# Rotary causal attention followed by expert-routed attention over eight batches

A Trainium2 kernel in raw Bass, and a series of changes to it. Each change is traced through the code, then its result is given.

The kernel lists the work of each phase in `PHASES` as items, and every engine walks the same lists through `run`, taking only the items that are its own. A causal phase issues 20 score units for each of four head pairs and places side jobs between them that prepare the next pair or batch; a routed phase issues 64 for each of two groups of four heads, with side jobs between them as well. The tensor engine writes scores and jobs into six `ring` banks of PSUM, the scalar engine exponentiates into six slots of `probs`, the vector engine does maxima, norms and scaling, and the pool engine does sums, rotations and low parts. Order comes from counting semaphores: `Count.after` gives the count once an item of the phase is done, and falls back to the phase's starting count when the phase has no such item.

## The inputs

The reference program's inputs, by name, type and shape:

~~~text
L0_attn_x: float32 [8, 1024, 128]
L0_attn_Wq: float32 [512, 128]
L0_attn_Wk: float32 [512, 128]
L0_attn_Wv: float32 [512, 128]
L0_attn_Wo: float32 [128, 512]
L0_ffn_router_prob: float32 [4, 256, 4]
L0_ffn_norm_w: float32 [128]
L0_ffn_norm_b: float32 [128]
L0_ffn_q_w: float32 [128, 128]
L0_ffn_q_b: float32 [128]
L0_ffn_k_w: float32 [128, 128]
L0_ffn_k_b: float32 [128]
L0_ffn_v_w: float32 [128, 128]
L0_ffn_v_b: float32 [128]
L0_ffn_o_w: float32 [128, 128]
L0_ffn_o_b: float32 [128]
~~~

## The kernel

This version passes the check below. Parts that the changes do not touch are left out, as marked.

~~~python
from contextlib import ExitStack
import concourse.bass as bass
from concourse import mybir
F32 = mybir.dt.float32
F32R = mybir.dt.float32r
BF16 = mybir.dt.bfloat16
ALU = mybir.AluOpType
ACT = mybir.ActivationFunctionType
AX_X = mybir.AxisListType.X
P = 128
B, T, E = 8, 1024, 128
H1, D1 = 8, 64
H2, D2 = 8, 16
EXPERTS = 4
NT = T // P
QT = 512
PAIRS, GROUPS = H1 // 2, H2 // 4
SCALE1, SCALE2 = D1 ** -0.5, E ** -0.5
EPS = 1e-5
NB, NP = 6, 6
NG = 3
UP, UG = 20, 64
SEL = 96
BIGNEG = -3.0e38
def width(t):
    return E >> (t * P // (T // EXPERTS))
def causal_units(qt):
    k = qt * 4
    return [[(kb, 0, 0)] for kb in range(k + 1)] + [[(k + 1, P, 0)], [(k + 2, 2 * P, 0), (k + 3, 3 * P, 2 * P)]]
# ... lines 30 to 32 left out
def unit_width(blocks):
    kb, q0, c0 = blocks[-1]
    return c0 + QT - q0
def staged(jobs, ahead):
    out = [("stage", j) for j in jobs[:ahead]]
    for n, j in enumerate(jobs):
        out += [j] + [("stage", k) for k in jobs[n + ahead:n + ahead + 1]]
    return out
def merged(a, b):
    out, k = [], 0
    for n, j in enumerate(a):
        out.append(j)
        while k * len(a) < len(b) * (n + 1):
            out.append(b[k])
            k += 1
    return out
def prep_pair(p):
    stacks = staged([("stk1", p, h, w, c) for h in range(2) for w in "qk" for c in range(2)], NG)
    maxima = [[("max1", p, h, qb, c) for qb in range(NT) for c in range(2) if c == 0 or qb >= 4]
              + [("dg1", p, h, 0)] for h in range(2)]
    cut = stacks.index(("stk1", p, 0, "k", 1)) + 1
    return stacks[:cut] + merged(maxima[0], stacks[cut:]) + merged(maxima[1], rotate(p + 1))
def rotate(p):
    return [("qk", p, t2) for t2 in range(4)] if p < PAIRS else []
def prep_group(g):
    stacks = staged([("stk2", g, h, w, c) for h in range(4) for w in "qk" for c in range(2)], 4)
    cuts = [stacks.index(("stk2", g, h, "k", 1)) + 1 for h in range(4)]
    jobs = stacks[:cuts[0]]
    for h in range(4):
        maxima = [("max2", g, h, qb, c) for qb in range(NT) for c in range(2)]
        for n, k in enumerate({2: [0, 1], 3: [2]}.get(h, [])):
            maxima[9 * n:9 * n] = [("dg2", g, k)]
            maxima[9 * n + 4:9 * n + 4] = [("inj2", g, k, 0)]
            maxima[9 * n + 6:9 * n + 6] = [("inj2", g, k, 1)]
        jobs += merged(maxima, stacks[cuts[h]:cuts[h + 1]] if h < 3 else []) + [("neg2", g, h)]
    return jobs + [("dg2", g, 3), ("inj2", g, 3, 0), ("inj2", g, 3, 1)]
def norm_in_halves(n):
    return [(k, n, c) for k in ("stats", "norm") for c in range(2)]
TAKE_IN = norm_in_halves("x") + [("y0T", c) for c in range(2)]
VALUES = [("V", t) for t in range(NT)]
PROJECT = [("oproj", c) for c in range(2)] + norm_in_halves("proj")
MIDDLE = ([("x1", c) for c in range(2)] + norm_in_halves("y") + norm_in_halves("xn")
          + [("xnT", c) for c in range(2)] + [("proj2", t) for t in range(NT)])
TRANSPOSE_OUT = [("o2T", c, g) for c in range(2) for g in range(2)]
FINISH = ([("aoT", c) for c in range(2)] + [("resid", c) for c in range(2)] + [("fproj", c) for c in range(2)]
          + norm_in_halves("f") + [("add", c) for c in range(2)])
STORE = [("store", c) for c in range(2)]
COST = {"stage": 0.05, "qk": 2.0, "stk1": 1.0, "stk2": 0.8, "max1": 0.6, "max2": 0.6, "dg1": 0.9, "dg2": 1.3, "neg2": 0.4,
        "inj2": 0.8, "sum1": 0.9, "recip": 0.9, "repeat": 1.0, "scale": 0.7, "stats": 1.2, "norm": 0.8, "oproj": 3.6, "V": 0.9,
        "proj2": 0.7, "o2T": 0.8, "aoT": 0.5, "y0T": 0.5, "xnT": 0.5, "resid": 1.6, "fproj": 1.0, "add": 0.6,
        "x1": 0.6, "store": 0.0, "loadA": 0.0, "loadB": 0.0}
def beside(side, jobs, first, slots):
    total, spent = sum(COST[j[0]] for j in jobs), 0.0
    for j in jobs:
        side.setdefault(first + min(slots - 1, int(spent * slots / total)), []).append(j)
        spent += COST[j[0]]
def divide(p, qt):
    return [("sum1", p, qt)] + [("recip", p, qt, n) for n in range(2)] + [("repeat", p, qt), ("scale", p, qt)]
def causal_phase(finish, middle):
    side = {}
    for p in range(PAIRS):
        for h in range(2):
            side.setdefault(UP * p + 1, []).append(("dg1", p, h, 1))
        if p:
            beside(side, divide(p - 1, 1), UP * p + 3, QT0_UNITS - 2)
    if finish:
        beside(side, TRANSPOSE_OUT + [("loadB",), ("loadA",)] + FINISH + STORE, 1, UP)
    else:
        side.setdefault(0, [])[:0] = [("loadB",), ("loadA",)] if middle else [("loadA",)]
    if middle:
        beside(side, MIDDLE, UP + 4, 2 * UP - 6)
    for p in range(PAIRS):
        beside(side, divide(p, 0), UP * p + QT0_UNITS + 3, UP - QT0_UNITS - 3)
        beside(side, prep_pair(p + 1) if p + 1 < PAIRS else prep_group(0) if middle else [], UP * p, UP)
    items = []
    assert all(j[0] != "dg2" for u in range(UP * (PAIRS - 1) + QT0_UNITS - 1) for j in side.get(u, []))
    for u in range(UP * PAIRS):
        items.append(("unit1", u))
        if u % 2 and u >= 3:
            items.append(("pv1", u - 3))
        items += side.get(u, [])
    return items + [("pv1", UP * PAIRS - 2)]
def routed_phase(causal_before):
    side = {}
    if causal_before:
        beside(side, divide(PAIRS - 1, 1), 0, 5)
        beside(side, TAKE_IN, 5, UG // 2)
    beside(side, prep_group(1), 0, UG)
    if causal_before:
        beside(side, rotate(0), UG - 8, 8)
        beside(side, VALUES + PROJECT, UG, UG - 4)
        beside(side, prep_pair(0), UG, UG)
    side.setdefault(UG - 2, []).append(("oev", 0, 0))
    side.setdefault(UG + 2, []).append(("oev", 0, 1))
    side.setdefault(2 * UG - 2, []).append(("oev", 1, 0))
    items = []
    for u in range(UG * GROUPS):
        items.append(("unit2", u))
        if u % 4 == 1 and u >= 5:
            items.append(("pv2", u - 5))
        items += side.get(u, [])
    return items + [("pv2", UG * GROUPS - 4), ("oev", 1, 1)]
PHASES = {
    "first": [("x1_free",), ("loadA",)] + TAKE_IN + rotate(0) + VALUES + prep_pair(0),
    "causal0": causal_phase(False, False),
    "second": divide(PAIRS - 1, 1) + PROJECT + TAKE_IN + rotate(0) + VALUES + prep_pair(0),
    "causal1": causal_phase(False, True),
    "routed0": routed_phase(True),
    "causal": causal_phase(True, True),
    "routed": routed_phase(True),
    "last": TRANSPOSE_OUT + [("loadB",)] + FINISH + STORE + MIDDLE + prep_group(0),
    "routed_last": routed_phase(False) + TRANSPOSE_OUT + FINISH + STORE,
}
LINKS = {"stats": 3, "dg1": 2, "neg2": 1, "o2T": 1, "resid": 1}
ACT_FREES = ("y0T", "V", "xnT", "aoT", "oproj", "stk1", "stk2", "sum1", "repeat", "inj2")
PE_JOBS = ("qk", "max1", "max2", "proj2", "o2T", "fproj") + ACT_FREES
def key1(item):
    return item[0] == "stk1" and item[3] == "k"
def act_frees(item):
    return item[0] in ACT_FREES and not key1(item)
def increments(item):
    k = item[0]
    if k == "unit1":
        qt, blocks, _ = UNITS1[item[1] % UP]
        adds = {0: 0, 1: 2 - qt}.get(blocks[0][0], len(blocks))
        return {"s_ready": 1, "exp_done": 1, **({"sum_done": adds} if adds else {})}
    if k == "unit2":
        return {"s_ready": 1, "exp_done": 1}
    if k in ("pv1", "pv2"):
        return {"pv_done": 2 if k == "pv1" else 4}
# ... lines 163 to 187 left out
SEMS = ("s_ready", "exp_done", "sum_done", "pv_done", "m_ready", "evac_done", "vec_done", "rope_done",
        "link", "xa_loaded", "xb_loaded", "out_stored", "stage_done", "pow_done", "low_done")
TOTAL = {n: {s: sum(increments(i).get(s, 0) for i in items) for s in SEMS} for n, items in PHASES.items()}
AFTER = {}
# ... lines 192 to 197 left out
class Count:
    def __init__(self, phase, before, loop=None):
        self.phase, self.before, self.loop = phase, before, loop
    def plus(self, sem, k):
        v = sum(TOTAL[n][sem] for n in self.before) + k
        if self.loop is not None:
            v = self.loop * (TOTAL["causal"][sem] + TOTAL["routed"][sem]) + v
        return v
    def start(self, sem):
        return self.plus(sem, 0)
    def after(self, sem, item):
        return self.plus(sem, AFTER.get((self.phase, sem, item), 0))
    def known(self, sem, item):
        return (self.phase, sem, item) in AFTER
BANKED = {n: [i for i in items if i[0] in PE_JOBS + ("unit1", "unit2")] for n, items in PHASES.items()}
BANK_AT = {n: {i: k for k, i in enumerate(items)} for n, items in BANKED.items()}
STACKS = {n: [i for i in items if i[0] in ("stk1", "stk2")] for n, items in PHASES.items()}
ROPES = {n: [i for i in items if i[0] == "qk"] for n, items in PHASES.items()}
def causal_routed_kernel(nc, x, wqk, wv, wo, w2, ow, bias2, o_b, norm_w, norm_b, rope_c, rope_s,
                         ident_in, mask_in, out):
    with ExitStack() as ctx:
        def sb(name, shape, dt=F32):
            return ctx.enter_context(nc.sbuf_tensor(name, shape, dt))
        def bank(name):
            return ctx.enter_context(nc.psum_tensor(name, [P, QT], F32))
# ... lines 223 to 273 left out
        ring = [bank(f"ring{n}") for n in range(NB)]
        O = [bank(f"attn{n}") for n in range(2)]
        sems = {n: ctx.enter_context(nc.semaphore(n)) for n in SEMS}
        s_ready, exp_done, sum_done, pv_done = (sems[n] for n in SEMS[:4])
        m_ready, evac_done, vec_done, rope_done = (sems[n] for n in SEMS[4:8])
        link, xa_loaded, xb_loaded, out_stored, stage_done, pow_done, low_done = (sems[n] for n in SEMS[8:])
        w_loaded = ctx.enter_context(nc.semaphore("w_loaded"))
        const_done = ctx.enter_context(nc.semaphore("const_done"))
        vec_consts = ctx.enter_context(nc.semaphore("vec_consts"))
        def pair_ops(p, h):
            s = stk[:, p % 2]
            return s[:, 3 * h], s[:, 3 * h + 1], s[:, 3 * h + 2]
        def group_ops(g, h):
            s = stk[:, g % 2]
            return s[:, h], s[:, 4 + h]
        def bank_of(c, item):
            return ring[BANK_AT[c.phase][item] % NB]
        def stage_tile(c, item):
            if item[0] == "stk2":
                return stage2[:, "qk".index(item[3]), item[4]]
            return stage[:, STACKS[c.phase].index(item) % NG]
        WEIGHTS = 12
        def run(eng, phase):
            done = []
            for name, b1, b2 in (("first", 0, None), ("causal0", 0, None), ("second", 1, None),
                                 ("causal1", 1, 0), ("routed0", 1, 0)):
                phase(Count(name, list(done)), b1, b2)
                done.append(name)
            with eng.Fori(2, B) as i:
                before = list(done)
                phase(Count("causal", before, i - 2), i, i - 1)
                phase(Count("routed", before + ["causal"], i - 2), i, i - 1)
            done += ["causal", "routed"] * (B - 2)
            for name in ("last", "routed_last"):
                phase(Count(name, list(done)), None, B - 1)
                done.append(name)
            return done
        block = ctx.enter_context(nc.Block())
        @block.sync
        def _(sp):
            sp.dma_start(ident[:], ident_in).then_inc(out_stored, 16)
            for dst, src in ((wv_sb, wv), (w2_sb, w2), (ow_sb, ow)):
                sp.dma_start(dst[:], src).then_inc(w_loaded, 16)
            sp.dma_start(stage[:, 0, 0, :], mask_in).then_inc(w_loaded, 16)
            sp.dma_start(wqk_sb[:], wqk.rearrange("e (p n) -> e p n", p=PAIRS)).then_inc(w_loaded, 16)
            sp.dma_start(wo_sb[:], wo.rearrange("(p r) n -> r p n", r=P)).then_inc(w_loaded, 16)
            sp.dma_start(cos_sb[:], rope_c.rearrange("(t p) d -> p t d", p=P)).then_inc(w_loaded, 16)
            sp.dma_start(sin_sb[:], rope_s.rearrange("(t p) d -> p t d", p=P)).then_inc(w_loaded, 16)
            for dst, src in ((bias2_bc, bias2), (ob_bc, o_b)):
# ... lines 323 to 326 left out
            ov = out.rearrange("(b t p) e -> b p t e", b=B, p=P)
            def phase(c, b1, b2):
                for item in PHASES[c.phase]:
                    if item[0] in ("loadA", "loadB"):
                        sp.wait_ge(m_ready, c.after("m_ready", TRANSPOSE_OUT[-1]))
                    if item[0] == "loadA":
                        b = 0 if c.phase == "first" else (b1 + 1) % B
                        sp.dma_start(xa[:], xv[b]).then_inc(xa_loaded, 16)
                    if item[0] == "loadB":
                        sp.dma_start(xb[:], xv[b2]).then_inc(xb_loaded, 16)
                    if item[0] == "store":
                        half = item[1]
                        b = b2 if c.phase == "routed_last" else b2 - 1
                        sp.wait_ge(vec_done, c.after("vec_done", ("add", half)))
                        sp.dma_start(ov[b][:, 4 * half:4 * half + 4], x1[:, 4 * half:4 * half + 4, :])\
                            .then_inc(out_stored, 16)
# ... lines 343 to 345 left out
        def _(pe):
            mm = nc.tensor.matmul
            def transpose4(dst, src_of):
                for t in range(4):
                    last = nc.tensor.transpose(dst[:, t * P:(t + 1) * P], src_of(t), ident[:])
                return last
            def free_bank(c, item):
                n = BANK_AT[c.phase][item]
                if n >= NB:
                    old = BANKED[c.phase][n - NB]
                    if old[0] in ("unit1", "unit2"):
                        pe.wait_ge(exp_done, c.after("exp_done", old))
                    elif act_frees(old):
                        pe.wait_ge(evac_done, c.after("evac_done", old))
                    else:
                        pe.wait_ge(vec_done, c.after("vec_done", old))
                return ring[n % NB]
            def unit1(c, item):
                u = item[1]
                p, (qt, blocks, h) = u // UP, UNITS1[u % UP]
                s = free_bank(c, item)
                q_op, k_hi, k_lo = pair_ops(p, h)
                pe.wait_ge(vec_done, c.after("vec_done", ("dg1", p, h, qt)))
                for kb, q0, c0 in blocks:
                    n = QT - q0
# ... lines 371 to 376 left out
                    if diagonal:
                        last = mm(s[:, c0:c0 + P], identb[:], maskt[:], start=False, stop=True,
                                  skip_group_check=True)
                last.then_inc(s_ready, 1)
            def pv1(c, item):
                u0 = item[1]
                p, (qt, blocks, _) = u0 // UP, UNITS1[u0 % UP]
                pe.wait_ge(exp_done, c.after("exp_done", ("unit1", u0 + 1)))
                if blocks[0][0] == 0:
                    before = ("scale", p - 1, qt)
# ... lines 387 to 397 left out
            def unit2(c, item):
                u = item[1]
                g, kb, qt, h = u // UG, u % UG // 8, u % 8 // 4, u % 4
                s = free_bank(c, item)
                if kb == 0:
                    pe.wait_ge(evac_done, c.after("evac_done", ("inj2", g, h, 1)))
                q_op, k_op = group_ops(g, h)
                mm(s[:, :], k_op[:, kb * P:(kb + 1) * P], q_op[:, qt * QT:(qt + 1) * QT],
                   start=True, stop=True).then_inc(s_ready, 1)
            def pv2(c, item):
                u0 = item[1]
                g, kb, qt = u0 // UG, u0 % UG // 8, u0 % 8 // 4
                pe.wait_ge(exp_done, c.after("exp_done", ("unit2", u0 + 3)))
                if kb == 0 and not g and qt:
                    pe.wait_ge(vec_done, c.after("vec_done", ("scale", PAIRS - 1, 1)))
                if kb == 0 and g:
                    pe.wait_ge(evac_done, c.after("evac_done", ("oev", g - 1, qt)))
# ... lines 415 to 419 left out
            def job(c, item):
                k = item[0]
                m = free_bank(c, item)
                if k == "y0T":
                    pe.wait_ge(vec_done, c.after("vec_done", ("norm", "x", item[1])))
                    last = transpose4(m, lambda t: xa[:, 4 * item[1] + t, :])
                if k == "V":
# ... lines 427 to 437 left out
                if k in ("stk1", "stk2"):
                    done, name = (stage_done, "stage_done") if key1(item) else (low_done, "low_done")
                    pe.wait_ge(done, c.after(name, ("stage", item)))
                    last = transpose4(m, lambda t: stage_tile(c, item)[:, t, :])
                if k == "max1":
                    _, p, h, qb, half = item
                    q_op, k_hi, _ = pair_ops(p, h)
                    pe.wait_ge(vec_done, c.after("vec_done", ("stk1", p, h, "k", 1)))
                    end = min((qb + 1) * P, (half + 1) * QT)
                    w = end - half * QT
# ... lines 448 to 453 left out
                if k == "sum1":
                    _, p, qt = item
                    u = UP * p + (QT0_UNITS if qt == 0 else UP) - 1
                    pe.wait_ge(sum_done, c.after("sum_done", ("unit1", u)))
                    for n in range(4):
                        h, c0 = n // 2, n % 2 * QT // 2
                        last = mm(m[32 * n:32 * n + 32, 0:QT // 2], ones_r[:, 0:32].bitcast(F32),
                                  acc[:, qt, h, c0:c0 + QT // 2], start=True, stop=True, skip_group_check=True)
                if k == "repeat":
                    _, p, qt = item
                    pe.wait_ge(vec_done, c.after("vec_done", ("recip", p, qt, 1)))
                    for n in range(4):
                        h, c0 = n // 2, n % 2 * QT // 2
# ... lines 467 to 470 left out
                if k == "max2":
                    _, g, h, qb, half = item
                    q_op, k_op = group_ops(g, h)
                    pe.wait_ge(evac_done, c.after("evac_done", ("stk2", g, h, "k", 1)))
                    last = mm(m[:, :], q_op[:, qb * P:(qb + 1) * P], k_op[:, half * QT:(half + 1) * QT],
                              start=True, stop=True)
                if k == "inj2":
                    _, g, h, qt = item
                    pe.wait_ge(vec_done, c.after("vec_done", ("dg2", g, h)))
                    last = mm(m[:, :], sel_r[:], dg[:, 2 * qt, :], start=True, stop=True)
                if k == "oproj":
                    pe.wait_ge(vec_done, c.after("vec_done", ("scale", PAIRS - 1, 1)))
                    for t in range(4):
                        q0 = (4 * item[1] + t) * P
# ... lines 485 to 487 left out
                if k == "xnT":
                    pe.wait_ge(vec_done, c.after("vec_done", ("norm", "xn", item[1])))
                    last = transpose4(m, lambda t: xn[:, 4 * item[1] + t, :])
                if k == "proj2":
# ... lines 492 to 509 left out
                last.then_inc(m_ready, 1)
            def phase(c, b1, b2):
                pe.wait_ge(exp_done, c.start("exp_done"))
                pe.wait_ge(vec_done, c.start("vec_done"))
                pe.wait_ge(evac_done, c.start("evac_done"))
                for item in PHASES[c.phase]:
                    if item[0] == "unit1":
                        unit1(c, item)
                    elif item[0] == "unit2":
                        unit2(c, item)
                    elif item[0] == "pv1":
                        pv1(c, item)
                    elif item[0] == "pv2":
                        pv2(c, item)
                    elif item[0] in PE_JOBS:
                        job(c, item)
# ... lines 526 to 530 left out
        def wait_for_source(eng, c, item):
            _, b, h, w, half = item
            if item[0] == "stk1":
                eng.wait_ge(rope_done, c.after("rope_done", ("qk", b, 2 * half + 1)))
            else:
                eng.wait_ge(vec_done, c.after("vec_done", ("proj2", 4 * half + 3)))
# ... lines 537 to 550 left out
        def _(act):
            def unit(c, item):
                k, u = item
                w = QT if k == "unit2" else unit_width(UNITS1[u % UP][1])
                act.wait_ge(s_ready, c.after("s_ready", item))
                if u >= NP:
                    if k == "unit1":
                        act.wait_ge(pv_done, c.after("pv_done", ("pv1", (u - NP) // 2 * 2)))
                        first = UNITS1[(u - NP) % UP][1][0][0] == 0
                        act.wait_ge(sum_done, c.after("sum_done", ("unit1", u - NP + 2 * first)))
                    else:
                        act.wait_ge(pv_done, c.after("pv_done", ("pv2", (u - NP) // 4 * 4)))
                nc.scalar.activation(probs[:, u % NP, 0:w], bank_of(c, item)[:, 0:w], ACT.Exp,
                                     scale=SCALE1 if k == "unit1" else SCALE2).then_inc(exp_done, 1)
            def copy_to_stage(c, item):
                n = STACKS[c.phase].index(item[1])
                ahead = NG if item[1][0] == "stk1" else 4
                if n >= ahead:
                    act.wait_ge(m_ready, c.after("m_ready", STACKS[c.phase][n - ahead]))
                else:
                    act.wait_ge(m_ready, c.start("m_ready"))
                wait_for_source(act, c, item[1])
                src, hi, _ = staging(c, item[1])
                if key1(item[1]):
                    hi = stage_tile(c, item[1]).rearrange("p t (r d) -> p t r d", r=2)
                nc.scalar.copy(hi, src).then_inc(stage_done, 1)
            def job(c, item):
                k = item[0]
                if k == "oev":
                    _, g, qt = item
                    act.wait_ge(pv_done, c.after("pv_done", ("pv2", UG * g + UG - 8 + 4 * qt)))
                    if g == 0 and c.known("m_ready", ("y0T", 1)):
                        act.wait_ge(m_ready, c.after("m_ready", ("y0T", 1)))
# ... lines 584 to 613 left out
                else:
                    nc.scalar.copy(dst, m[:, :]).then_inc(evac_done, 1)
            def phase(c, b1, b2):
                act.wait_ge(vec_done, c.start("vec_done"))
                act.wait_ge(pv_done, c.start("pv_done"))
                act.wait_ge(sum_done, c.start("sum_done"))
                for item in PHASES[c.phase]:
                    if item[0] in ("unit1", "unit2"):
                        unit(c, item)
                    elif item[0] == "stage":
                        copy_to_stage(c, item)
                    elif "evac_done" in increments(item):
                        job(c, item)
# ... lines 627 to 632 left out
        def _(pool):
            def unit1(c, item):
                u = item[1]
                p, (qt, blocks, h) = u // UP, UNITS1[u % UP]
# ... lines 637 to 639 left out
                if blocks[0][0] == 1 and c.known("m_ready", ("sum1", p - 1, qt)):
                    pool.wait_ge(m_ready, c.after("m_ready", ("sum1", p - 1, qt)))
                a = acc[:, qt, h, :]
                if blocks[0][0] == 1:
                    first, src = probs[:, (u - 2) % NP, :], probs[:, u % NP, :]
                    q0 = blocks[0][1]
                    if q0:
                        nc.gpsimd.tensor_tensor(a[:, 0:q0], first[:, 0:q0], zero[:].to_broadcast([P, q0]), ALU.add)\
                            .then_inc(sum_done, 1)
                    nc.gpsimd.tensor_tensor(a[:, q0:], first[:, q0:], src[:, 0:QT - q0], ALU.add).then_inc(sum_done, 1)
                    return
                for n, (kb, q0, c0) in enumerate(blocks):
                    if n:
                        pool.wait_ge(sum_done, c.plus("sum_done", AFTER[c.phase, "sum_done", item] - 1))
                    else:
                        pool.wait_ge(sum_done, c.after("sum_done", ("unit1", u - 2)))
                    nc.gpsimd.tensor_tensor(a[:, q0:], a[:, q0:], probs[:, u % NP, c0:c0 + QT - q0], ALU.add)\
                        .then_inc(sum_done, 1)
            def qk(c, item):
                _, p, t2 = item
                pool.wait_ge(vec_done, c.after("vec_done", item))
                r = rq[:, 2 * t2:2 * t2 + 2].rearrange("p t h d -> p (t h d)")
                s = rtmp[:].rearrange("p t h d -> p (t h d)")
                nc.gpsimd.tensor_tensor(r, r, s, ALU.add).then_inc(rope_done, 1)
            def low_part(c, item):
                pool.wait_ge(stage_done, c.after("stage_done", item))
                wait_for_source(pool, c, item[1])
                src, hi, lo = staging(c, item[1])
                nc.gpsimd.tensor_tensor(lo, src, hi.bitcast(F32), ALU.subtract).then_inc(low_done, 1)
            def power(c, item):
                _, n, half = item
                tiles = slice(4 * half, 4 * half + 4)
                pool.wait_ge(vec_done, c.after("vec_done", item))
                nc.gpsimd.tensor_tensor(rstd[:, int(n != "y"), tiles], var[:, tiles], neghalf[:, tiles], ALU.pow)\
                    .then_inc(pow_done, 1)
            def phase(c, b1, b2):
                pool.wait_ge(m_ready, c.start("m_ready"))
                for item in PHASES[c.phase]:
                    if item[0] == "unit1":
                        unit1(c, item)
                    elif item[0] == "qk":
                        qk(c, item)
                    elif item[0] == "stats":
                        power(c, item)
                    elif item[0] == "stage" and not key1(item[1]):
                        low_part(c, item)
# ... lines 686 to 697 left out
        def _(dve):
            V = nc.vector
            class Chain:
                def __init__(self, c, item):
                    self.c, self.item, self.n = c, item, 0
                def wait(self):
                    self.n += 1
                    all_links = increments(self.item)["link"]
                    at = AFTER[self.c.phase, "link", self.item] - all_links + self.n
                    dve.wait_ge(link, self.c.plus("link", at))
            def tiles_of(n):
                buffers = {"x": (xa, xa), "proj": (attn, attn), "y": (x1, xn), "xn": (xn, xn), "f": (xn, xn)}
                src, dst = buffers[n]
                return lambda t: src[:, t, :], lambda t: dst[:, t, :]
            def stats(c, ch, n, half):
                a = 4 * half
                ts = slice(a, a + 4)
                for t in range(a, a + 4):
                    last = V.bn_stats(st[:, t, :], tiles_of(n)[0](t))
                last.then_inc(link, 1)
                ch.wait()
                V.tensor_tensor(sums[:, ts, :], st[:, ts, 1:3], st[:, ts, 4:6], ALU.add)
                V.tensor_tensor(diff[:, ts], st[:, ts, 1], st[:, ts, 4], ALU.subtract).then_inc(link, 1)
                ch.wait()
                V.tensor_scalar(mean[:, int(n != "y"), ts], sums[:, ts, 0], 0.5, None, ALU.mult)
                V.tensor_scalar(vpart[:, ts], sums[:, ts, 1], 1.0 / E, EPS, ALU.mult, ALU.add)
                V.tensor_tensor(diff2[:, ts], diff[:, ts], diff[:, ts], ALU.mult).then_inc(link, 1)
                ch.wait()
                return V.scalar_tensor_tensor(out=var[:, ts], in0=diff2[:, ts], scalar=0.25, in1=vpart[:, ts],
                                              op0=ALU.mult, op1=ALU.add)
            def normalise(n, half):
                src, dst = tiles_of(n)
                for t in range(4 * half, 4 * half + 4):
                    last = V.tensor_scalar(dst(t), src(t), mean[:, int(n != "y"), t:t + 1],
                                           rstd[:, int(n != "y"), t:t + 1], ALU.subtract, ALU.mult)
                return last
            def job(c, item):
                k = item[0]
                ch = Chain(c, item)
                m = None
                if k in PE_JOBS:
                    m = bank_of(c, item)
                    dve.wait_ge(m_ready, c.after("m_ready", item))
                if k not in ("max1", "max2"):
                    dve.wait_ge(vec_done, c.plus("vec_done", AFTER[c.phase, "vec_done", item] - 1))
                if k == "stats":
                    _, n, half = item
                    if n == "x":
                        dve.wait_ge(xa_loaded, c.start("xa_loaded") if c.phase != "first" else 16)
                    if n == "proj":
                        dve.wait_ge(evac_done, c.after("evac_done", ("oproj", half)))
                    last = stats(c, ch, n, half)
                if k == "norm":
                    _, n, half = item
                    dve.wait_ge(pow_done, c.after("pow_done", ("stats", n, half)))
                    last = normalise(n, half)
                if k == "qk":
                    _, p, t2 = item
                    n = ROPES[c.phase].index(item)
                    if n:
                        dve.wait_ge(rope_done, c.after("rope_done", ROPES[c.phase][n - 1]))
                    mv4 = m[:, :].rearrange("p (t h d) -> p t h d", t=2, h=4)
                    s = rtmp[:]
                    hd = D1 // 2
                    ts = slice(2 * t2, 2 * t2 + 2)
                    cosb = cos_sb[:, ts, :].unsqueeze(2).to_broadcast([P, 2, 8, hd])
                    V.tensor_tensor(rq[:, ts].rearrange("p t h (x d) -> p t (h x) d", x=2),
                                    m[:, :].rearrange("p (t h d) -> p t h d", t=2, h=8), cosb, ALU.mult)
                    for lo, hi in ((0, hd), (hd, 0)):
                        sinb = sin_sb[:, ts, lo:lo + hd].unsqueeze(2).to_broadcast([P, 2, 4, hd])
                        last = V.tensor_tensor(s[:, :, :, lo:lo + hd], mv4[:, :, :, hi:hi + hd], sinb, ALU.mult)
                if k == "stk1":
                    _, p, h, _, half = item
                    dve.wait_ge(evac_done, c.after("evac_done", item))
                    _, hi, lo = pair_ops(p, h)
                    cs = slice(half * QT, (half + 1) * QT)
                    last = V.tensor_tensor(lo[:, cs], m[:, :], hi[:, cs].bitcast(F32), ALU.subtract)
                if k == "max1":
                    _, p, h, qb, half = item
                    w = min((qb + 1) * P, (half + 1) * QT) - half * QT
                    last = V.tensor_reduce(mx[:, h, qb, half:half + 1], m[:, 0:w], AX_X, ALU.max)
                if k == "max2":
                    _, g, h, qb, half = item
                    last = V.tensor_reduce(mx2[:, h % 2, qb, half:half + 1], m[:, :], AX_X, ALU.max)
                if k == "dg1":
                    _, p, h, qt = item
                    if qt == 0:
                        dve.wait_ge(vec_done, c.after("vec_done", ("max1", p, h, NT - 1, 1)))
                        V.tensor_reduce(m8[:, h, :], mx[:, h], AX_X, ALU.max).then_inc(link, 1)
                        ch.wait()
                        V.tensor_scalar(m8n[:, h, :], m8[:, h, :], -1.0, None, ALU.mult).then_inc(link, 1)
                        ch.wait()
                        if c.known("s_ready", ("unit1", UP * p - UP + QT0_UNITS - 1)):
                            dve.wait_ge(s_ready, c.after("s_ready", ("unit1", UP * p - UP + QT0_UNITS - 1)))
                    else:
                        dve.wait_ge(s_ready, c.after("s_ready", ("unit1", UP * p - 1)))
                    last = V.tensor_tensor(
                        dg[:, 2 * h + qt, :].rearrange("p (t q) -> p t q", t=4),
                        ident[:].unsqueeze(1).to_broadcast([P, 4, P]),
                        m8n[:, h, 4 * qt:4 * qt + 4].unsqueeze(2).to_broadcast([P, 4, P]), ALU.mult)
                if k == "neg2":
                    _, g, h = item
                    dve.wait_ge(vec_done, c.after("vec_done", ("max2", g, h, NT - 1, 1)))
                    V.tensor_reduce(m8[:, 0, :], mx2[:, h % 2], AX_X, ALU.max).then_inc(link, 1)
                    ch.wait()
                    last = V.tensor_scalar(m2n[:, h, :], m8[:, 0, :], -1.0, None, ALU.mult)
                if k == "dg2":
                    _, g, h = item
                    if h:
                        dve.wait_ge(m_ready, c.after("m_ready", ("inj2", g, h - 1, 1)))
                    u = ("unit1", UP * (PAIRS - 1) + QT0_UNITS - 1)
                    if c.known("s_ready", u):
                        dve.wait_ge(s_ready, c.after("s_ready", u))
                    for qt in range(2):
                        last = V.tensor_tensor(
                            dg[:, 2 * qt, :].rearrange("p (t q) -> p t q", t=4),
                            ident[:].unsqueeze(1).to_broadcast([P, 4, P]),
                            m2n[:, h, 4 * qt:4 * qt + 4].unsqueeze(2).to_broadcast([P, 4, P]), ALU.mult)
                if k == "recip":
                    _, p, qt, n = item
                    dve.wait_ge(evac_done, c.after("evac_done", ("sum1", p, qt)))
                    o = ot[:, p, qt * QT + n * P:qt * QT + (n + 1) * P]
                    last = V.reciprocal(o, o)
                if k == "scale":
                    _, p, qt = item
                    dve.wait_ge(evac_done, c.after("evac_done", ("repeat", p, qt)))
                    dve.wait_ge(pv_done, c.after("pv_done", ("pv1", UP * p + (QT0_UNITS if qt == 0 else UP) - 2)))
                    o = ot[:, p, qt * QT:(qt + 1) * QT]
                    last = V.tensor_tensor(o, O[qt][:, :], o, ALU.mult)
                if k == "x1":
                    half = item[1]
                    ts = slice(4 * half, 4 * half + 4)
                    dve.wait_ge(out_stored, c.after("out_stored", STORE[-1]))
                    dve.wait_ge(xb_loaded, c.after("xb_loaded", ("loadB",)))
                    last = V.tensor_tensor(x1[:, ts, :], attn[:, ts, :], xb[:, ts, :], ALU.add)
                if k == "proj2":
# ... lines 834 to 849 left out
                if k == "resid":
                    dve.wait_ge(m_ready, c.after("m_ready", ("aoT", half)))
                    normalise("y", half).then_inc(link, 1)
                    ch.wait()
# ... lines 854 to 865 left out
                last.then_inc(vec_done, 1)
            def phase(c, b1, b2):
                for item in PHASES[c.phase]:
                    if "vec_done" in increments(item):
                        job(c, item)
            dve.wait_ge(w_loaded, 16 * WEIGHTS)
            dve.wait_ge(out_stored, 16)
            V.memset(mx[:], BIGNEG).then_inc(vec_consts, 1)
            V.tensor_copy(maskt[:], stage[:, 0, 0, :]).then_inc(vec_consts, 1)
            V.tensor_copy(identb[:], ident[:]).then_inc(vec_consts, 1)
            dve.wait_ge(vec_consts, 3)
            dve.wait_ge(const_done, 9)
            run(dve, phase)
def _constants(np):
    inv = (np.float32(1.0) / np.float32(10000.0) ** (np.arange(0, D1, 2, dtype=np.float32) / np.float32(D1)))
    ang = np.arange(T, dtype=np.float32)[:, None] * inv[None, :].astype(np.float32)
    cos, sin = np.cos(ang).astype(np.float32), np.sin(ang).astype(np.float32)
    return {
        "rope_c": cos, "rope_s": np.concatenate([-sin, sin], 1),
        "ident": np.eye(P, dtype=np.float32),
        "mask": np.tril(np.full((P, P), -1e30, np.float32), -1),
    }
def kernel(**inputs):
# ... lines 889 to 905 left out
    args = [nc.dram_tensor(f"{n}_dram", v.shape, mybir.dt.from_np(v.dtype), kind="ExternalInput").ap()
            for n, v in arrays.items()]
    out = nc.dram_tensor("out_dram", (B * T, E), F32, kind="ExternalOutput").ap()
# ... lines 909 to 912 left out
~~~

## The check

Each version is built for the chip and then run in the instruction-level simulator with its race detector on. The run must end, and the outputs must be finite and agree with the reference within bounds. A version can fail by a data race (a PSUM bank conflict among them), a semaphore race, a deadlock, NaN or inf, wrong values, a read of memory that it has not written, or a refusal by the build. The simulator fills memory that was never written with NaN and refuses most reads of bytes that still belong to an earlier tile.

## Change 1, to the kernel above

~~~diff
--- before.py
+++ after.py
@@ -99,13 +99,20 @@
         beside(side, TRANSPOSE_OUT + [("loadB",), ("loadA",)] + FINISH + STORE, 1, UP)
     else:
         side.setdefault(0, [])[:0] = [("loadB",), ("loadA",)] if middle else [("loadA",)]
+    if not middle:
+        beside(side, TAKE_IN, UP * (PAIRS - 1), 5)
+        beside(side, rotate(0), UP * (PAIRS - 1) + 5, 3)
     if middle:
         beside(side, MIDDLE, UP + 4, 2 * UP - 6)
     for p in range(PAIRS):
         beside(side, divide(p, 0), UP * p + QT0_UNITS + 3, UP - QT0_UNITS - 3)
-        beside(side, prep_pair(p + 1) if p + 1 < PAIRS else prep_group(0) if middle else [], UP * p, UP)
+        if p + 1 < PAIRS or middle:
+            beside(side, prep_pair(p + 1) if p + 1 < PAIRS else prep_group(0), UP * p, UP)
+        else:
+            beside(side, prep_pair(0), UP * p + 8, UP - 8)
     items = []
-    assert all(j[0] != "dg2" for u in range(UP * (PAIRS - 1) + QT0_UNITS - 1) for j in side.get(u, []))
+    assert all(j[0] != "dg2" and j[:2] != ("dg1", 0) for u in range(UP * (PAIRS - 1), UP * (PAIRS - 1) + QT0_UNITS - 1)
+               for j in side.get(u, []))
     for u in range(UP * PAIRS):
         items.append(("unit1", u))
         if u % 2 and u >= 3:
@@ -135,7 +142,7 @@
 PHASES = {
     "first": [("x1_free",), ("loadA",)] + TAKE_IN + rotate(0) + VALUES + prep_pair(0),
     "causal0": causal_phase(False, False),
-    "second": divide(PAIRS - 1, 1) + PROJECT + TAKE_IN + rotate(0) + VALUES + prep_pair(0),
+    "second": VALUES + divide(PAIRS - 1, 1) + PROJECT,
     "causal1": causal_phase(False, True),
     "routed0": routed_phase(True),
     "causal": causal_phase(True, True),
@@ -743,7 +750,7 @@
                 if k == "stats":
                     _, n, half = item
                     if n == "x":
-                        dve.wait_ge(xa_loaded, c.start("xa_loaded") if c.phase != "first" else 16)
+                        dve.wait_ge(xa_loaded, c.after("xa_loaded", ("loadA",)))
                     if n == "proj":
                         dve.wait_ge(evac_done, c.after("evac_done", ("oproj", half)))
                     last = stats(c, ch, n, half)
@@ -787,8 +794,9 @@
                         ch.wait()
                         V.tensor_scalar(m8n[:, h, :], m8[:, h, :], -1.0, None, ALU.mult).then_inc(link, 1)
                         ch.wait()
-                        if c.known("s_ready", ("unit1", UP * p - UP + QT0_UNITS - 1)):
-                            dve.wait_ge(s_ready, c.after("s_ready", ("unit1", UP * p - UP + QT0_UNITS - 1)))
+                        u = UP * ((p - 1) % PAIRS) + QT0_UNITS - 1
+                        if c.phase != "first":
+                            dve.wait_ge(s_ready, c.after("s_ready", ("unit1", u)))
                     else:
                         dve.wait_ge(s_ready, c.after("s_ready", ("unit1", UP * p - 1)))
                     last = V.tensor_tensor(
~~~

The change moves batch 1's `TAKE_IN`, `rotate(0)` and `prep_pair(0)` from `second` into the last pair of `causal0`, and rewrites two waits in the vector engine's `job`. Two things are to be checked: whether `stats` on `xa` waits for the load that `loadA` issues in `causal0`, and whether each `vec_done` count that `unit1` awaits for its `dg1` is reached without that unit's own completion.

`loadA` stands in `side[0]` of `causal0`, and `first` holds the one load before it, so `c.after("xa_loaded", ("loadA",))` in `causal0` is 16 + 16 = 32. The `stats` items lie beside unit 60 and later. That wait covers batch 1's load.

`unit1` awaits `c.after("vec_done", ("dg1", p, h, qt))`, and `after` gives the phase's start only when the phase has no such item. `prep_pair(0)` now puts `("dg1", 0, h, 0)` beside unit 68 or later of `causal0`. Unit 0 belongs to pair 0 and the first query half, so the tensor engine's first unit awaits that entry's count.

The vector engine raises `vec_done` once per job, in its FIFO order. Before this `dg1` come the 12 `max1` jobs of its head, each behind `m_ready` from a matmul that follows unit 68. `dg1` itself awaits `s_ready` of unit 65, the 66th increment, while none has been given. Unit 0 needs `dg1`, and `dg1` needs units 0 to 65 on the same tensor queue: a deadlock.

Verdict: it deadlocks.

Result: the version deadlocked.

~~~text
DeadlockException: Deadlock detected!
simulate(): machine quiescent with 41 timeline(s) still parked — deadlock:
  core 0 I-13697: parked on SemWait { wait: SyncWait { sync_type: semaphore, id: 112, ant_name: Some("stage_done"), wait_mode: sem_ge_imm, wait_value: Some(9), wait_reg: None }, receive_overhead_ns: 8 }
  core 0 I-15620: parked on SemWait { wait: SyncWait { sync_type: semaphore, id: 104, ant_name: Some("m_ready"), wait_mode: sem_ge_imm, wait_value: Some(53), wait_reg: None }, receive_overhead_ns: 11 }
  core 0 I-344: parked on DeviceAcquire { device: Engine { engine: PE, component: WAIT_STAGE }, role: OTHER, parts: DeviceParts { mask: 65535, mode: 0 } }
[cut]
~~~

## Change 2, to the kernel above

~~~diff
--- before.py
+++ after.py
@@ -88,7 +88,7 @@
         spent += COST[j[0]]
 def divide(p, qt):
     return [("sum1", p, qt)] + [("recip", p, qt, n) for n in range(2)] + [("repeat", p, qt), ("scale", p, qt)]
-def causal_phase(finish, middle):
+def causal_phase(finish, middle, pairs=range(PAIRS)):
     side = {}
     for p in range(PAIRS):
         for h in range(2):
@@ -99,19 +99,27 @@
         beside(side, TRANSPOSE_OUT + [("loadB",), ("loadA",)] + FINISH + STORE, 1, UP)
     else:
         side.setdefault(0, [])[:0] = [("loadB",), ("loadA",)] if middle else [("loadA",)]
+    if not middle and PAIRS - 1 in pairs:
+        beside(side, TAKE_IN, UP * (PAIRS - 1), 5)
+        beside(side, rotate(0), UP * (PAIRS - 1) + 5, 3)
     if middle:
         beside(side, MIDDLE, UP + 4, 2 * UP - 6)
     for p in range(PAIRS):
         beside(side, divide(p, 0), UP * p + QT0_UNITS + 3, UP - QT0_UNITS - 3)
-        beside(side, prep_pair(p + 1) if p + 1 < PAIRS else prep_group(0) if middle else [], UP * p, UP)
+        if p + 1 < PAIRS or middle:
+            beside(side, prep_pair(p + 1) if p + 1 < PAIRS else prep_group(0), UP * p, UP)
+        else:
+            beside(side, prep_pair(0), UP * p + 8, UP - 8)
     items = []
-    assert all(j[0] != "dg2" for u in range(UP * (PAIRS - 1) + QT0_UNITS - 1) for j in side.get(u, []))
-    for u in range(UP * PAIRS):
+    assert all(j[0] != "dg2" and j[:2] != ("dg1", 0) for u in range(UP * (PAIRS - 1), UP * (PAIRS - 1) + QT0_UNITS - 1)
+               for j in side.get(u, []))
+    first, end = UP * pairs[0], UP * (pairs[-1] + 1)
+    for u in range(first, end):
         items.append(("unit1", u))
-        if u % 2 and u >= 3:
+        if u % 2 and u >= first + 3:
             items.append(("pv1", u - 3))
         items += side.get(u, [])
-    return items + [("pv1", UP * PAIRS - 2)]
+    return items + [("pv1", end - 2)]
 def routed_phase(causal_before):
     side = {}
     if causal_before:
@@ -134,8 +142,9 @@
     return items + [("pv2", UG * GROUPS - 4), ("oev", 1, 1)]
 PHASES = {
     "first": [("x1_free",), ("loadA",)] + TAKE_IN + rotate(0) + VALUES + prep_pair(0),
-    "causal0": causal_phase(False, False),
-    "second": divide(PAIRS - 1, 1) + PROJECT + TAKE_IN + rotate(0) + VALUES + prep_pair(0),
+    "causal0": causal_phase(False, False, range(PAIRS - 1)),
+    "causal0_end": causal_phase(False, False, range(PAIRS - 1, PAIRS)),
+    "second": VALUES + divide(PAIRS - 1, 1) + PROJECT,
     "causal1": causal_phase(False, True),
     "routed0": routed_phase(True),
     "causal": causal_phase(True, True),
@@ -743,7 +752,7 @@
                 if k == "stats":
                     _, n, half = item
                     if n == "x":
-                        dve.wait_ge(xa_loaded, c.start("xa_loaded") if c.phase != "first" else 16)
+                        dve.wait_ge(xa_loaded, c.after("xa_loaded", ("loadA",)))
                     if n == "proj":
                         dve.wait_ge(evac_done, c.after("evac_done", ("oproj", half)))
                     last = stats(c, ch, n, half)
@@ -787,8 +796,9 @@
                         ch.wait()
                         V.tensor_scalar(m8n[:, h, :], m8[:, h, :], -1.0, None, ALU.mult).then_inc(link, 1)
                         ch.wait()
-                        if c.known("s_ready", ("unit1", UP * p - UP + QT0_UNITS - 1)):
-                            dve.wait_ge(s_ready, c.after("s_ready", ("unit1", UP * p - UP + QT0_UNITS - 1)))
+                        u = UP * ((p - 1) % PAIRS) + QT0_UNITS - 1
+                        if c.phase != "first":
+                            dve.wait_ge(s_ready, c.after("s_ready", ("unit1", u)))
                     else:
                         dve.wait_ge(s_ready, c.after("s_ready", ("unit1", UP * p - 1)))
                     last = V.tensor_tensor(
~~~

The change defines `causal0` for the first three pairs and a new phase `causal0_end` for the last, moves batch 1's preparation into the latter, and shortens `second`. Two things are to be checked: whether `run` issues on every engine the phases that compute batch 0's last pair and prepare batch 1, and whether `dg1` for pair 0 waits until `dg` has been read.

`run` names the phases for every engine, and its tuple reads `first`, `causal0`, `second`, `causal1`, `routed0`. `PHASES` holds `causal0_end`, but neither the tuple, the loop nor the tail names it. `causal0` stops at unit 59, so batch 0's units 60 to 79, `divide(2, 1)` from slot 63, `divide(3, 0)` from slot 69 and batch 1's preparation are issued by no engine.

`dg1` for pair 0 with `qt` = 0 asks for `("unit1", 65)`. The phases that do issue it are `first`, where the wait is skipped, and `routed0` and `routed`, where `after` gives the start, which counts every earlier unit. `dg` is safe.

`scale` leaves a result in `ot[:, p, qt * QT:(qt + 1) * QT]`. `second` runs `divide(3, 1)`, then `("oproj", 0)`, which awaits `("scale", PAIRS - 1, 1)` and takes `q0` = 0, 128, 256, 384. For pair 3 those are columns 0 to 511, which belong to `divide(3, 0)`. The projection reads `ot` where nothing was written. `V` would also use batch 0's input, but that shows only in compared outputs.

Verdict: it reads memory that it has not written, or goes out of bounds.

Result: the version read memory that it had not written, or went out of bounds.

~~~text
RuntimeError: Attempt to read data for sbuf tensor ot (id: 36) accessed memory that's uninitialized
~~~

## Change 3, to the kernel above

~~~diff
--- before.py
+++ after.py
@@ -88,7 +88,7 @@
         spent += COST[j[0]]
 def divide(p, qt):
     return [("sum1", p, qt)] + [("recip", p, qt, n) for n in range(2)] + [("repeat", p, qt), ("scale", p, qt)]
-def causal_phase(finish, middle):
+def causal_phase(finish, middle, pairs=range(PAIRS)):
     side = {}
     for p in range(PAIRS):
         for h in range(2):
@@ -99,19 +99,27 @@
         beside(side, TRANSPOSE_OUT + [("loadB",), ("loadA",)] + FINISH + STORE, 1, UP)
     else:
         side.setdefault(0, [])[:0] = [("loadB",), ("loadA",)] if middle else [("loadA",)]
+    if not middle and PAIRS - 1 in pairs:
+        beside(side, TAKE_IN, UP * (PAIRS - 1), 5)
+        beside(side, rotate(0), UP * (PAIRS - 1) + 5, 3)
     if middle:
         beside(side, MIDDLE, UP + 4, 2 * UP - 6)
     for p in range(PAIRS):
         beside(side, divide(p, 0), UP * p + QT0_UNITS + 3, UP - QT0_UNITS - 3)
-        beside(side, prep_pair(p + 1) if p + 1 < PAIRS else prep_group(0) if middle else [], UP * p, UP)
+        if p + 1 < PAIRS or middle:
+            beside(side, prep_pair(p + 1) if p + 1 < PAIRS else prep_group(0), UP * p, UP)
+        else:
+            beside(side, prep_pair(0), UP * p + 8, UP - 8)
     items = []
-    assert all(j[0] != "dg2" for u in range(UP * (PAIRS - 1) + QT0_UNITS - 1) for j in side.get(u, []))
-    for u in range(UP * PAIRS):
+    assert all(j[0] != "dg2" and j[:2] != ("dg1", 0) for u in range(UP * (PAIRS - 1), UP * (PAIRS - 1) + QT0_UNITS - 1)
+               for j in side.get(u, []))
+    first, end = UP * pairs[0], UP * (pairs[-1] + 1)
+    for u in range(first, end):
         items.append(("unit1", u))
-        if u % 2 and u >= 3:
+        if u % 2 and u >= first + 3:
             items.append(("pv1", u - 3))
         items += side.get(u, [])
-    return items + [("pv1", UP * PAIRS - 2)]
+    return items + [("pv1", end - 2)]
 def routed_phase(causal_before):
     side = {}
     if causal_before:
@@ -134,8 +142,9 @@
     return items + [("pv2", UG * GROUPS - 4), ("oev", 1, 1)]
 PHASES = {
     "first": [("x1_free",), ("loadA",)] + TAKE_IN + rotate(0) + VALUES + prep_pair(0),
-    "causal0": causal_phase(False, False),
-    "second": divide(PAIRS - 1, 1) + PROJECT + TAKE_IN + rotate(0) + VALUES + prep_pair(0),
+    "causal0": causal_phase(False, False, range(PAIRS - 1)),
+    "causal0_end": causal_phase(False, False, range(PAIRS - 1, PAIRS)),
+    "second": VALUES + divide(PAIRS - 1, 1) + PROJECT,
     "causal1": causal_phase(False, True),
     "routed0": routed_phase(True),
     "causal": causal_phase(True, True),
@@ -295,7 +304,8 @@
         WEIGHTS = 12
         def run(eng, phase):
             done = []
-            for name, b1, b2 in (("first", 0, None), ("causal0", 0, None), ("second", 1, None),
+            for name, b1, b2 in (("first", 0, None), ("causal0", 0, None), ("causal0_end", 0, None),
+                                 ("second", 1, None),
                                  ("causal1", 1, 0), ("routed0", 1, 0)):
                 phase(Count(name, list(done)), b1, b2)
                 done.append(name)
@@ -743,7 +753,7 @@
                 if k == "stats":
                     _, n, half = item
                     if n == "x":
-                        dve.wait_ge(xa_loaded, c.start("xa_loaded") if c.phase != "first" else 16)
+                        dve.wait_ge(xa_loaded, c.after("xa_loaded", ("loadA",)))
                     if n == "proj":
                         dve.wait_ge(evac_done, c.after("evac_done", ("oproj", half)))
                     last = stats(c, ch, n, half)
@@ -787,8 +797,9 @@
                         ch.wait()
                         V.tensor_scalar(m8n[:, h, :], m8[:, h, :], -1.0, None, ALU.mult).then_inc(link, 1)
                         ch.wait()
-                        if c.known("s_ready", ("unit1", UP * p - UP + QT0_UNITS - 1)):
-                            dve.wait_ge(s_ready, c.after("s_ready", ("unit1", UP * p - UP + QT0_UNITS - 1)))
+                        u = UP * ((p - 1) % PAIRS) + QT0_UNITS - 1
+                        if c.phase != "first":
+                            dve.wait_ge(s_ready, c.after("s_ready", ("unit1", u)))
                     else:
                         dve.wait_ge(s_ready, c.after("s_ready", ("unit1", UP * p - 1)))
                     last = V.tensor_tensor(
~~~

The change splits `causal0` into two phases, lists `causal0_end` in `PHASES` and `run`, and moves batch 1's `TAKE_IN`, `rotate(0)` and `prep_pair(0)` there from `second`. Two things are to be checked: whether `unit1` in each phase awaits a `vec_done` count for `dg1` that earlier work supplies, and whether slots of `probs` and `ring` are free when `causal0_end` first writes them.

Batch 0's `("dg1", 0, h, 0)` stands in `first`. In `causal0` the loop stops at unit 59 while `prep_pair(0)` sits beside units 68 to 79, so `after` falls back to the start, which counts `first`. `prep_pair(1)` to `prep_pair(3)` lie beside units 0 to 59, each one pair ahead. Pair 3's count in `causal0_end` is therefore the start again, and the `("dg1", 0, h, 0)` in that phase meets no unit of pair 0. The `qt` = 1 entries lie beside units 1, 21, 41 and 61, before the second-half units that begin six into each pair. Every awaited count comes from earlier work.

`BANK_AT` restarts in `causal0_end`, so its first six items skip the waits of `free_bank`. The tensor engine's `phase` first awaits the starts of `exp_done`, `vec_done` and `evac_done`, which count the readers of all six `ring` banks.

Units 60 to 65 reuse the `probs` slots of 54 to 59. Their last `pv1` is `("pv1", 58)`, the tail of `causal0`, and the scalar engine's `phase` awaits the starts of `pv_done` and `sum_done`. From unit 66 the awaited items lie in the phase itself.

Verdict: it passes the check.

Result: the version passed the check.

## Change 4, on top of change 3

~~~diff
--- before.py
+++ after.py
@@ -753,7 +753,7 @@
                 if k == "stats":
                     _, n, half = item
                     if n == "x":
-                        dve.wait_ge(xa_loaded, c.after("xa_loaded", ("loadA",)))
+                        dve.wait_ge(xa_loaded, c.start("xa_loaded") if c.phase != "first" else 16)
                     if n == "proj":
                         dve.wait_ge(evac_done, c.after("evac_done", ("oproj", half)))
                     last = stats(c, ch, n, half)
@@ -797,9 +797,8 @@
                         ch.wait()
                         V.tensor_scalar(m8n[:, h, :], m8[:, h, :], -1.0, None, ALU.mult).then_inc(link, 1)
                         ch.wait()
-                        u = UP * ((p - 1) % PAIRS) + QT0_UNITS - 1
-                        if c.phase != "first":
-                            dve.wait_ge(s_ready, c.after("s_ready", ("unit1", u)))
+                        if c.known("s_ready", ("unit1", UP * p - UP + QT0_UNITS - 1)):
+                            dve.wait_ge(s_ready, c.after("s_ready", ("unit1", UP * p - UP + QT0_UNITS - 1)))
                     else:
                         dve.wait_ge(s_ready, c.after("s_ready", ("unit1", UP * p - 1)))
                     last = V.tensor_tensor(
~~~

The change restores the earlier forms of two waits: `stats` on `xa` uses `c.start("xa_loaded")` outside `first`, and `dg1` waits on `s_ready` only where `c.known` finds the unit. Two things are to be checked: whether `c.start("xa_loaded")` in `causal0_end` counts batch 1's load, and whether `dg1` for pair 0 writes `dg` only after the last pair's first-half units have read it.

`loadA` occurs in `first` and in the causal phases, where it stands in `side[0]` unless `finish` is set. Of the two split phases only `causal0` covers slot 0, since `causal0_end` begins at unit 60. `c.start("xa_loaded")` in `causal0_end` therefore sums `first` and `causal0`: 16 + 16 = 32, which is batch 1's load. A routed phase finds its load in the causal phase before it, and `first`, where load and `stats` share a phase, has the literal 16.

For pair 0 the unit index is 0 - 20 + 6 - 1 = -15, which no phase knows, so `dg1` makes no `s_ready` wait. It writes `dg[:, 2 * h + qt, :]` with `qt` = 0, the part used by units 60 to 65. It first awaits `vec_done` for `("max1", 0, h, NT - 1, 1)`, and that reduction awaited `m_ready` of its own matmul.

`prep_pair(0)` begins beside unit 68, so the matmul is issued after unit 65. The Trainium skill's page "TensorE: Matmul & The Clock Gate" states that matmuls start and complete in program order. That `m_ready` count proves the reads of `dg` finished, so the write is ordered.

Verdict: it passes the check.

Result: the version passed the check.

## Change 5, to the kernel above

~~~diff
--- before.py
+++ after.py
@@ -77,8 +77,8 @@
 FINISH = ([("aoT", c) for c in range(2)] + [("resid", c) for c in range(2)] + [("fproj", c) for c in range(2)]
           + norm_in_halves("f") + [("add", c) for c in range(2)])
 STORE = [("store", c) for c in range(2)]
-COST = {"stage": 0.05, "qk": 2.0, "stk1": 1.0, "stk2": 0.8, "max1": 0.6, "max2": 0.6, "dg1": 0.9, "dg2": 1.3, "neg2": 0.4,
-        "inj2": 0.8, "sum1": 0.9, "recip": 0.9, "repeat": 1.0, "scale": 0.7, "stats": 1.2, "norm": 0.8, "oproj": 3.6, "V": 0.9,
+COST = {"stage": 0.05, "qk": 2.0, "stk1": 0.6, "stk2": 0.6, "max1": 0.6, "max2": 0.6, "dg1": 0.9, "dg2": 1.3, "neg2": 0.4,
+        "inj2": 0.8, "sum1": 0.9, "recip": 0.9, "scale": 0.7, "stats": 1.2, "norm": 0.8, "oproj": 3.6, "V": 0.9,
         "proj2": 0.7, "o2T": 0.8, "aoT": 0.5, "y0T": 0.5, "xnT": 0.5, "resid": 1.6, "fproj": 1.0, "add": 0.6,
         "x1": 0.6, "store": 0.0, "loadA": 0.0, "loadB": 0.0}
 def beside(side, jobs, first, slots):
@@ -87,7 +87,7 @@
         side.setdefault(first + min(slots - 1, int(spent * slots / total)), []).append(j)
         spent += COST[j[0]]
 def divide(p, qt):
-    return [("sum1", p, qt)] + [("recip", p, qt, n) for n in range(2)] + [("repeat", p, qt), ("scale", p, qt)]
+    return [("sum1", p, qt)] + [("recip", p, qt, n) for n in range(4)] + [("scale", p, qt)]
 def causal_phase(finish, middle):
     side = {}
     for p in range(PAIRS):
@@ -119,7 +119,6 @@
         beside(side, TAKE_IN, 5, UG // 2)
     beside(side, prep_group(1), 0, UG)
     if causal_before:
-        beside(side, rotate(0), UG - 8, 8)
         beside(side, VALUES + PROJECT, UG, UG - 4)
         beside(side, prep_pair(0), UG, UG)
     side.setdefault(UG - 2, []).append(("oev", 0, 0))
@@ -133,9 +132,9 @@
         items += side.get(u, [])
     return items + [("pv2", UG * GROUPS - 4), ("oev", 1, 1)]
 PHASES = {
-    "first": [("x1_free",), ("loadA",)] + TAKE_IN + rotate(0) + VALUES + prep_pair(0),
+    "first": [("x1_free",), ("loadA",)] + TAKE_IN + VALUES + prep_pair(0),
     "causal0": causal_phase(False, False),
-    "second": divide(PAIRS - 1, 1) + PROJECT + TAKE_IN + rotate(0) + VALUES + prep_pair(0),
+    "second": divide(PAIRS - 1, 1) + PROJECT + TAKE_IN + VALUES + prep_pair(0),
     "causal1": causal_phase(False, True),
     "routed0": routed_phase(True),
     "causal": causal_phase(True, True),
~~~

The change drops `repeat` from `divide` and `COST`, issues four `recip` jobs instead of two, lowers two costs, and removes `rotate(0)` from `first`, `second` and `routed_phase`. Two things are to be checked: whether all columns of `ot` that `recip` and `scale` read hold the matching sums, and whether `rq` holds the current batch's rotated pair 0 when its `stk1` jobs are staged.

`sum1` writes `m[32 * n:32 * n + 32, 0:QT // 2]`, so a half's sums occupy 256 columns in four groups of 32 partitions. Four `recip` jobs of 128 columns address 512 columns of `ot`; `n` = 2 and 3 lie beyond those 256. With `repeat` gone, the groups are not spread to the rows that `scale` multiplies. That is a fault, but the first `divide` lies in `causal0`, from slot 9.

`first` precedes it and now ends in `TAKE_IN + VALUES + prep_pair(0)`. `prep_pair(0)` opens with three `stage` items, and its rotation is `rotate(1)`, merged with the second head's maxima after all eight stacks. `wait_for_source` asks for `rope_done` after `("qk", 0, 2 * half + 1)`; `first` has no such item, so the count is 0 and the wait passes at once.

The vector engine's first `qk` writing `rq` is `("qk", 1, 0)`, behind the first head's `max1` jobs, which need the `stk1` matmuls and so the staging. The first staging copy therefore reads `rq` before anything was written there.

Verdict: it reads memory that it has not written, or goes out of bounds.

Result: the version read memory that it had not written, or went out of bounds.

~~~text
RuntimeError: Attempt to read data for sbuf tensor rq (id: 28) accessed memory that's uninitialized
~~~

## Change 6, on top of change 3

~~~diff
--- before.py
+++ after.py
@@ -113,13 +113,12 @@
     items = []
     assert all(j[0] != "dg2" and j[:2] != ("dg1", 0) for u in range(UP * (PAIRS - 1), UP * (PAIRS - 1) + QT0_UNITS - 1)
                for j in side.get(u, []))
-    first, end = UP * pairs[0], UP * (pairs[-1] + 1)
-    for u in range(first, end):
+    for u in range(UP * PAIRS):
         items.append(("unit1", u))
-        if u % 2 and u >= first + 3:
+        if u % 2 and u >= 3:
             items.append(("pv1", u - 3))
         items += side.get(u, [])
-    return items + [("pv1", end - 2)]
+    return items + [("pv1", UP * PAIRS - 2)]
 def routed_phase(causal_before):
     side = {}
     if causal_before:
~~~

The change makes the item loop of `causal_phase` run over all pairs again, whatever `pairs` holds, while `PHASES` and `run` keep both `causal0` and `causal0_end`. Two things are to be checked: whether `stk` holds batch 0's operands for every pair that `causal0_end` issues, and whether the `vec_done` count `unit1` awaits for `("dg1", 0, h, 0)` can be reached before that unit runs.

The branch that adds `prep_pair(0)` tests `p + 1 < PAIRS or middle`, not `pairs`, so both split phases have it beside units 68 to 79. With `range(UP * PAIRS)` both now emit it, and both emit units 0 to 79. `pair_ops` takes `stk[:, p % 2]`, and the `prep_pair(0)` of `causal0` refills `stk[:, 0]` from an `rq` that still holds pair 3. `causal0_end` would issue pair 0 again on those operands. That fault lies a phase after the next one.

In `causal0` the item `("dg1", 0, h, 0)` now exists, so `after` no longer falls back to the start. Unit 0, first on the tensor engine, awaits the `vec_done` count of that late `dg1`.

`vec_done` rises once per vector job, in FIFO order. The 12 `max1` jobs of that head come first, each behind `m_ready` of a matmul issued after unit 68. `dg1` also awaits `s_ready` of unit 65, which is 66 increments; `first` has no units, so the count is 0. Unit 0 waits for `dg1`, `dg1` waits for units 0 to 65, and `causal0` deadlocks.

Verdict: it deadlocks.

Result: the version deadlocked.

~~~text
DeadlockException: Deadlock detected!
simulate(): machine quiescent with 41 timeline(s) still parked — deadlock:
  core 0 I-10804: parked on SemWait { wait: SyncWait { sync_type: semaphore, id: 100, ant_name: Some("s_ready"), wait_mode: sem_ge_imm, wait_value: Some(1), wait_reg: None }, receive_overhead_ns: 8 }
  core 0 I-10806: parked on DeviceAcquire { device: Engine { engine: Activation, component: WAIT_STAGE }, role: OTHER, parts: DeviceParts { mask: 65535, mode: 0 } }
  core 0 I-15515: parked on SemWait { wait: SyncWait { sync_type: semaphore, id: 112, ant_name: Some("stage_done"), wait_mode: sem_ge_imm, wait_value: Some(9), wait_reg: None }, receive_overhead_ns: 8 }
[cut]
~~~
